# A change to a kernel

A Trainium2 kernel in raw Bass. Each change is traced through the code before it is run; then its result is given, and at the end why.

## The inputs

The reference program's inputs, by name, type and shape:

~~~text
x: float32 [16, 512, 128]
adj: float32 [512, 512]
L0_gnn_alpha_train: float32 [512]
L0_gnn_w: float32 [128, 128]
L0_gnn_d: float32 [128]
L0_gnn_fc_in_w: float32 [128, 128]
L0_gnn_fc_in_b: float32 [128]
L1_gnn_node_vec1: float32 [512, 10]
L1_gnn_node_vec2: float32 [10, 512]
L1_gnn_W: float32 [896, 128]
L1_gnn_b: float32 [128]
~~~

## The kernel

This version passes the check below. Parts that the changes do not touch are left out, as marked.

~~~python
import concourse.bass as bass
from concourse import mybir
from contextlib import ExitStack
from math import comb
def graph_resnorm_kernel(nc, x, xT, adj, alpha, wT, dvec, fcw, bin_, nv1T, nv2, W, bout, out):
    F32 = mybir.dt.float32
    F32R = mybir.dt.float32r
    ALU = mybir.AluOpType
    ACT = mybir.ActivationFunctionType
    AX = mybir.AxisListType
    P = nc.NUM_PARTITIONS
    B, N, D = x.shape
    NT = N // P
    GB = 4
    G = B // GB
    RANK = nv1T.shape[0]
    STEPS = 8
    DT = 1.0 / STEPS
    EPS = 1e-5
    I3 = J3 = 3
    NP5 = 5
    PW = 3 * D
    NV = 4
    ctx = ExitStack()
    with ctx:
        def sb(name, shape, dt=F32):
            return ctx.enter_context(nc.sbuf_tensor(name, shape, dt))
        def pb(name, shape, dt=F32):
            return ctx.enter_context(nc.psum_tensor(name, shape, dt))
        def sem(name):
            return ctx.enter_context(nc.semaphore(name))
        def f32(ap):
            return ap.bitcast(F32)
        ident = sb("ident", [P, P])
        identdt = sb("identdt", [P, P])
        TA = [[sb(f"A{k}T_{part}", [P, NT, N], F32R) for part in ("hi", "lo")] for k in (1, 2, 3)]
        RC = [sb(f"R_{part}", [P, I3, J3 * D], F32R) for part in ("hi", "lo")]
        WC = [sb(f"WP_{part}", [P, NP5 * D], F32R) for part in ("hi", "lo")]
        wp = sb("wp", [P, NP5, D])
        wp_more = sb("wp_more", [P, 2, D])
        bias_out = sb("bias_out", [P, 2, D])
        g_bias = sb("g_bias", [P, NT, D])
# ... lines 43 to 46 left out
        eps_c = sb("eps_c", [P, 1])
        x_in = sb("x_in", [P, GB, NT * D])
        xt_in = sb("xt_in", [P, GB, N])
        xs = [sb(f"x_{part}", [P, 2, NT, D], F32R) for part in ("hi", "lo")]
        yT = [[sb(f"y{i}T_{part}", [P, 2, N], F32R) for part in ("hi", "lo")] for i in range(I3)]
        Z0 = sb("Z0", [P, NT, GB, D])
        Z1 = sb("Z1", [P, NT, GB, D])
        Z2 = [sb(f"Z2_{part}", [P, NT, GB * D], F32R) for part in ("hi", "lo")]
        U = [sb(f"U_{part}", [P, NT, GB * D], F32R) for part in ("hi", "lo")]
        x2 = sb("x2", [P, NT, GB, D])
        x2T = [sb(f"x2T_{part}", [P, 2, GB, D], F32R) for part in ("hi", "lo")]
# ... lines 58 to 66 stand in the diff
        gcol = sb("gcol", [P, NT])
        ccol = sb("ccol", [P, NT])
        dcol = sb("dcol", [P, 2])
        wT_in = sb("wT_in", [P, D])
        wTs = sb("wTs", [P, D])
        fcw_in = sb("fcw_in", [P, D])
        b_in = sb("b_in", [P, 1])
        RF = sb("RF", [P, I3, J3, D])
# ... lines 75 to 77 left out
        Vs = [sb(f"V_{part}", [P, I3, NT, NV], F32R) for part in ("hi", "lo")]
# ... lines 79 to 86 left out
        adj_in = x2[:, :, :, :].rearrange("p t b d -> p t (b d)")
        A = Z0[:, :, :, :].rearrange("p t b d -> p t (b d)")
        As = U
        CP = Z1[:, :, :, :].rearrange("p t b d -> p (t b) d")[:, 0:STEPS + 1, :]
        relu = outb[:, 0, :, :].rearrange("p b d -> p (b d)")
        left = [pb(f"left{i}", [P, 512]) for i in range(2)]
        right = [pb(f"right{i}", [P, 512]) for i in range(2)]
# ... lines 94 to 102 stand in the diff
            sem, ("ident_step", "gate_exp", "gate_step", "d_step", "a_step"))
        a_high, a_low, at_turned, t_high, t_low, t_made = map(
            sem, ("a_high", "a_low", "at_turned", "t_high", "t_low", "t_made"))
        cp_made, cp_copied, fc_made, r_level, rc_high, rc_low = map(
            sem, ("cp_made", "cp_copied", "fc_made", "r_level", "rc_high", "rc_low"))
        q_made, q_scaled, q_turned, q_copied = map(sem, ("q_made", "q_scaled", "q_turned", "q_copied"))
# ... lines 109 to 116 left out
        xs_high, xs_low, xts_high, xts_low = map(sem, ("xs_high", "xs_low", "xts_high", "xts_low"))
        y_made, o1_made, o2_made, left_drained, yT_high = map(
            sem, ("y_made", "o1_made", "o2_made", "left_drained", "yT_high"))
        right_made, inner_mid, inner_base, inner_low = map(
            sem, ("right_made", "inner_mid", "inner_base", "inner_low"))
        u_high, u_low, base_full = map(sem, ("u_high", "u_low", "base_full"))
        ln1_stat, ln1_root, ln1_norm, x2_ready, turn_made, x2T_high, x2T_low = map(
            sem, ("ln1_stat", "ln1_root", "ln1_norm", "x2_ready", "turn_made", "x2T_high", "x2T_low"))
        wide_made, mixed, tail_taken, adapt_sum, res_full, ln2_stat, ln2_root, ln2_norm, out_ready = map(
# ... lines 126 to 161 stand in the diff
        def left_use(stage, g):
            if isinstance(g, int) and g == 0:
                return left_uses(FIRST).index(stage)
            per = len(left_uses(STEADY))
            order = LAST if isinstance(g, int) and g == G else STEADY
            return per * g + (left_uses(FIRST).__len__() - per + left_uses(order).index(stage))
        def left_bank(stage, g):
# ... lines 169 to 174 stand in the diff
            return pe.matmul(bank, weights[1], moving[0], start=False, stop=last)
        def run(engine, stages):
            for stage in FIRST:
                if stage[0] in stages:
                    stages[stage[0]](0, *stage[1:])
            with engine.Fori(1, G) as g:
                for stage in STEADY:
                    if stage[0] in stages:
                        stages[stage[0]](g, *stage[1:])
            for stage in LAST:
                if stage[0] in stages:
                    stages[stage[0]](G, *stage[1:])
# ... lines 187 to 191 left out
        def _(sp):
            def load(g, b):
                n = GB * g + b
                if not (isinstance(g, int) and g == 0):
                    sp.wait_ge(inner_base, NT * GB * g + NT * (b + 1 - GB))
                sp.dma_start(x_in[:, b, :], x_v[:, bass.ds(n, 1), :].squeeze(1)).then_inc(x_loaded[b], 16)
                sp.dma_start(xt_in[:, b, :], xT_v[:, bass.ds(n, 1), :].squeeze(1)).then_inc(xt_loaded[b], 16)
# ... lines 199 to 205 stand in the diff
                load(0, b)
            sp.dma_start(nv1_in[:, :, :], nv1T.rearrange("r (t p) -> r t p", t=NT)).then_inc(nv_loaded, 16)
            sp.dma_start(nv2_in[:, :], nv2).then_inc(nv_loaded, 16)
            w_rows = W.rearrange("(m d) e -> d m e", d=D)
            sp.dma_start(wp[:, 0:3, :], w_rows[:, 0:3, :]).then_inc(wp_loaded, 16)
            sp.dma_start(wp_more[:, :, :], w_rows[:, 3:5, :]).then_inc(wp_loaded, 16)
            sp.dma_start(wp[:, 3:5, :], w_rows[:, 5:7, :]).then_inc(wp_loaded, 16)
# ... lines 213 to 222 left out
            for i in range(2):
                sp.wait_ge(slot_free[i], 16 * (1 + G * NT // 2))
        @block.scalar
# ... lines 226 to 254 stand in the diff
            def soft(g, t):
                act.wait_ge(zneg_done, t + 1)
                nc.scalar.activation(prob[:, 0, :], relu[:, :], ACT.Exp, bias=zneg[:, t:t + 1],
                                     accum_out=zsum[:, t:t + 1]).then_inc(z_exp, 1)
                act.wait_ge(zrec_done, t + 1)
                nc.scalar.activation(prob[:, 1, :], prob[:, 0, :], ACT.Copy, scale=zrec[:, t:t + 1],
                                     accum_out=a1[:, t:t + 1]).then_inc(a_done, 1)
            def wp_high(g):
                act.wait_ge(wp_step, 2)
                nc.scalar.activation(WC[0][:, :], wp[:, :, :].rearrange("p m d -> p (m d)"),
                                     ACT.Copy).then_inc(wc_high, 1)
            def split_x(g, b):
# ... lines 267 to 273 stand in the diff
                n = GB * g + b
                act.wait_ge(xt_loaded[b], 16 * g + 16)
                if not (isinstance(n, int) and n < 2):
                    act.wait_ge(right_made, NT * (n - 1))
# ... lines 278 to 284 stand in the diff
            def inner(g, b, t):
                at = NT * (GB * g + b) + t
                act.wait_ge(right_made, at + 1)
                bank = right[t % 2]
                nc.scalar.activation(Z2[0][:, t, b * D:(b + 1) * D], bank[:, 2 * D:3 * D],
                                     ACT.Copy)
                nc.scalar.activation(Z1[:, t, b, :], bank[:, D:2 * D], ACT.Copy).then_inc(inner_mid, 1)
            def outer1(g, t):
                act.wait_ge(left_drained, left_use(("O1", t), g) + 1)
                nc.scalar.activation(U[0][:, t, :], Z1[:, t, :, :].rearrange("p b d -> p (b d)"),
                                     ACT.Copy).then_inc(u_high, 1)
# ... lines 296 to 303 stand in the diff
                                            scale=ln["r"][:, u % 2, b:b + 1])
            def scale1(g, u):
                act.wait_ge(ln1_norm, NORM * (NT * (g - 1) + u + 1))
                for b in range(GB):
                    last = scale(LN[0], b, u, x2[:, u, b, :], x2[:, u, b, :])
                last.then_inc(x2_ready, 1)
            def turned(g, u):
# ... lines 311 to 314 left out
            def mix(g, u, half):
                at = 2 * (NT * (g - 1) + u) + half
# ... lines 317 to 319 left out
                for m, factor in enumerate((a1, a2)):
                    last = nc.scalar.activation(adapt[:, m, :, :], tail_v[:, :, m * D:(m + 1) * D],
                                                ACT.Copy, scale=factor[:, u:u + 1])
                last.then_inc(tail_taken, 1)
            def scale2(g, u):
                act.wait_ge(ln2_norm, NORM * (NT * (g - 1) + u + 1))
                act.wait_ge(slot_free[u % 2], 16 * (NT // 2 * (g - 1) + u // 2 + 1))
# ... lines 327 to 335 stand in the diff
            nc.gpsimd.memset(ident[:, :], 0.0).then_inc(ident_step, 1)
            nc.gpsimd.memset(eps_c[:, :], EPS).then_inc(ident_step, 1)
            pool.wait_ge(ident_step, 2)
            nc.gpsimd.affine_select(out=ident[:, :], in_=ident[:, :], compare_op=ALU.not_equal, fill=1.0,
                                    base=0, pattern=[[-1, P]], channel_multiplier=1).then_inc(ident_step, 1)
# ... lines 341 to 350 left out
            def split_x(g, b):
# ... lines 352 to 356 left out
            def split_xT(g, b):
                n = GB * g + b
                pool.wait_ge(xts_high, n + 1)
                nc.gpsimd.tensor_tensor(yT[0][1][:, b % 2, :], xt_in[:, b, :], f32(yT[0][0][:, b % 2, :]),
                                        ALU.subtract).then_inc(xts_low, 1)
            def outer1(g, t):
# ... lines 363 to 376 stand in the diff
                pool.wait_ge(tail_taken, at + 1)
                nc.gpsimd.tensor_tensor(adapt[:, 0, :, :], adapt[:, 0, :, :], adapt[:, 1, :, :],
                                        ALU.add).then_inc(adapt_sum, 1)
                pool.wait_ge(adapt_sum, at + 1)
                pool.wait_ge(mixed, MIX * (at + 1))
                nc.gpsimd.tensor_tensor(r, r, adapt[:, 0, :, :], ALU.add).then_inc(res_full, 1)
            run(pool, {"W": mix, "wp": wp_low, "splitx": split_x, "splitxT": split_xT, "O1": outer1, "base": base})
# ... lines 384 to 389 stand in the diff
            dve.wait_ge(w_loaded, 16)
            v.tensor_scalar(wTs[:, :], wT_in[:, :], dcol[:, 1:2], DT, ALU.mult, ALU.mult).then_inc(d_step, 1)
            dve.wait_ge(gate_exp, 1)
            v.tensor_scalar(esum[:, :, 1], esum[:, :, 0], 1.0, None, ALU.add).then_inc(gate_step, 1)
            dve.wait_ge(gate_step, 1)
            v.reciprocal(esum[:, :, 2], esum[:, :, 1]).then_inc(gate_step, 1)
            dve.wait_ge(gate_step, 2)
# ... lines 397 to 450 stand in the diff
                dve.wait_ge(v_step, 3 * r + 2)
                v.tensor_tensor(Vs[1][:, r, :, :], V[:, :, NV * r:NV * r + NV], f32(Vs[0][:, r, :, :]),
                                ALU.subtract).then_inc(v_step, 1)
            def power3(g, mt):
                dve.wait_ge(t_high, 2 * NT + mt + 1)
                v.tensor_tensor(TA[2][1][:, mt, :], wide[:, mt % 2, :], f32(TA[2][0][:, mt, :]),
                                ALU.subtract).then_inc(t_low, 1)
                if mt == 0:
# ... lines 459 to 472 left out
                    for k in range(STEPS + 1):
                        src = turn[:, D + STEPS - k:D + STEPS - k + 1]
# ... lines 475 to 477 left out
            def vec(g, r):
                dve.wait_ge(v_made, r + 1)
                made = turn[:, 256 + 64 * r:256 + 64 * r + NT * NV].rearrange("p (t c) -> p t c", t=NT)
# ... lines 481 to 486 left out
            def vecT(g):
# ... lines 488 to 491 left out
            def bias_part(g):
                dve.wait_ge(gb_made, 1)
                v.tensor_copy(g_bias[:, :, :].rearrange("p t d -> p (t d)"), wide[:, 1, :]).then_inc(gb_copied, 1)
            def soft(g, t):
# ... lines 496 to 502 left out
                v.tensor_scalar(zneg[:, t:t + 1], zmax[:, t:t + 1], -1.0, None, ALU.mult).then_inc(zneg_done, 1)
                dve.wait_ge(z_exp, t + 1)
                v.reciprocal(zrec[:, t:t + 1], zsum[:, t:t + 1]).then_inc(zrec_done, 1)
            def coef(g):
                dve.wait_ge(bout_loaded, 16)
                dve.wait_ge(a_done, NT)
# ... lines 509 to 515 stand in the diff
            def inner(g, b, t):
                at = NT * (GB * g + b) + t
                bank = right[t % 2]
                dve.wait_ge(inner_mid, at + 1)
                v.tensor_tensor(Z0[:, t, b, :], bank[:, 0:D], x_in[:, b, t * D:(t + 1) * D],
                                ALU.add).then_inc(inner_base, 1)
                v.tensor_tensor(Z2[1][:, t, b * D:(b + 1) * D], bank[:, 2 * D:3 * D],
                                f32(Z2[0][:, t, b * D:(b + 1) * D]), ALU.subtract).then_inc(inner_low, 1)
            def outer1(g, t):
                dve.wait_ge(o1_made, NT * (g - 1) + t + 1)
                dve.wait_ge(inner_mid, NT * GB * g)
                z1 = Z1[:, t, :, :].rearrange("p b d -> p (b d)")
                v.tensor_tensor(z1, left_bank(("O1", t), g)[:, :], z1, ALU.add).then_inc(left_drained, 1)
            def stats(ln, src, u, step, at):
# ... lines 530 to 561 stand in the diff
                dve.wait_ge(o2_made, q + 1)
                dve.wait_ge(base_full, q + 1)
                v.tensor_tensor(x2[:, u, :, :].rearrange("p b d -> p (b d)"), left_bank(("O2", u), g)[:, :],
                                Z0[:, u, :, :].rearrange("p b d -> p (b d)"), ALU.add).then_inc(left_drained, 1)
            def stat1(g, u):
                dve.wait_ge(left_drained, left_use(("O2", u), g) + 1)
                stats(LN[0], x2[:, u, :, :], u, ln1_stat, STAT * (NT * (g - 1) + u))
            def norm1(g, u):
                q = NT * (g - 1) + u
                dve.wait_ge(ln1_root, q + 1)
                rsqrt(LN[0], u, ln1_norm, NORM * q)
            def turned(g, u):
                dve.wait_ge(x2T_high, NT * (g - 1) + u + 1)
                v.tensor_tensor(x2T[1][:, u % 2, :, :].rearrange("p b d -> p (b d)"), turn[:, :],
                                f32(x2T[0][:, u % 2, :, :].rearrange("p b d -> p (b d)")),
                                ALU.subtract).then_inc(x2T_low, 1)
# ... lines 578 to 583 stand in the diff
                    dve.wait_ge(mixed, MIX * at + n)
                    v.scalar_tensor_tensor(r, wide[:, :, n * D:(n + 1) * D], factor[:, u:u + 1], r,
                                           ALU.mult, ALU.add).then_inc(mixed, 1)
            def stat2(g, u):
                q = NT * (g - 1) + u
                dve.wait_ge(res_full, 2 * (q + 1))
                stats(LN[1], res[:, u % 2, :, :], u, ln2_stat, STAT * q)
            def norm2(g, u):
# ... lines 592 to 598 stand in the diff
        @block.tensor
        def _(pe):
            pe.wait_ge(d_step, 2)
# ... lines 602 to 637 stand in the diff
                    pe.wait_ge(rc_high, 1)
                if mt >= 2:
                    pe.wait_ge(t_low, 2 * NT + mt - 1)
                power(3, mt, wide[:, mt % 2, :])
            def vec(g, r):
# ... lines 643 to 647 left out
                src, cols, mats = (1, 2, TA[0]) if r == 0 else (r - 1, NV, TA[2])
# ... lines 649 to 656 left out
            def vecT(g):
# ... lines 658 to 662 left out
            def bias_part(g):
# ... lines 664 to 668 left out
            def soft(g, t):
# ... lines 670 to 673 left out
                pe.matmul(tail[:, :], nv1_in[:, t, :], nv2_in[:, :], start=True, stop=True).then_inc(z_made, 1)
            def left_free(stage, g):
                use = left_use(stage, g)
                if isinstance(use, int) and use < 2:
                    return
                pe.wait_ge(left_drained, use - 1)
# ... lines 680 to 687 stand in the diff
                                     [a[:, kt, :] for a in TA[i - 1]], kt == 0, kt == NT - 1)
                    last.then_inc(y_made, 1)
                return stage
            def inner(g, b, t):
                at = NT * (GB * g + b) + t
# ... lines 693 to 695 left out
                if isinstance(g, int) and b == 0 and t == 0:
                    pe.wait_ge(rc_low, 1)
                if not (isinstance(at, int) and at < 2):
                    pe.wait_ge(inner_low, at - 1)
                for i in range(I3):
                    last = three(pe, right[t % 2][:, 0:J3 * D], [a[:, b % 2, t * P:(t + 1) * P] for a in yT[i]],
                                 [a[:, i, :] for a in RC], i == 0, i == I3 - 1)
# ... lines 703 to 714 stand in the diff
                    last.then_inc(made, 1)
                return stage
            def turned(g, u):
                q = NT * (g - 1) + u
                pe.wait_ge(x2_ready, q + 1)
                for b in range(GB):
                    last = pe.transpose(turn[:, b * P:(b + 1) * P], x2[:, u, b, :], ident[:, :])
                last.then_inc(turn_made, 1)
            def mix(g, u, half):
                q = NT * (g - 1) + u
                pe.wait_ge(x2T_low, q + 1)
                if u or half:
                    pe.wait_ge(mixed, MIX * (2 * q + half))
                    pe.wait_ge(tail_taken, 2 * q + half)
                if u == 0 and half == 0:
                    pe.wait_ge(wc_low, 1)
                for t in range(2):
                    weights = [a[:, u % 2, 2 * half + t, :] for a in x2T]
# ... lines 733 to 739 stand in the diff
           L1_gnn_node_vec1, L1_gnn_node_vec2, L1_gnn_W, L1_gnn_b):
    import numpy as np
    import concourse.bacc as bacc
    from concourse.bass_utils import run_bass_kernel_spmd
    B, N, D = x.shape
    T = 4
# ... lines 746 to 770 left out
~~~

## The check

Each version is built for the chip and then run in the instruction-level simulator with its race detector on. The run must end, and the outputs must be finite and agree with the reference within bounds. A version can fail by a data race, a semaphore race, a deadlock, NaN or inf, wrong values, a read of memory that it has not written, or a refusal by the build. The simulator fills memory that was never written with NaN and refuses most reads of bytes that still belong to an earlier tile. The race detector takes semaphore waits and drains, with what follows from them, as order. Queue order serves between TensorE's matmuls and transposes, except in the row-tile case below; on another engine it does not order a compute instruction's write after an earlier compute instruction's read, whatever the distance. It also counts as data races, when nothing orders them, two engines on one PSUM bank and 32-partition quadrant, reads included; two matmuls from different row tiles of one tiling mode into one bank and quadrant; and two Pool instructions in which different Q7 cores both read or both write the same 16 partitions, the cores being counted from each operand's start partition. A wait on an engine's compute instruction covers its earlier compute instructions. Most reads of SBUF or PSUM bytes last written under another tensor's name are refused, padding included.

## Change 1, to the kernel above

~~~diff
--- before.py
+++ after.py
@@ -58,9 +58,8 @@
         res = sb("res", [P, 2, GB, D])
         adapt = sb("adapt", [P, 2, 2, D])
         outb = sb("outb", [P, 2, GB, D])
-        LN = [dict({"st": sb(f"st{l}", [P, 2, GB, 6])},
-                   **{name: sb(f"{name}{l}", [P, 2, GB]) for name in (
-                       "msum", "mdif", "m2", "mean", "within", "between", "ve", "sd", "r0", "q", "q2", "r", "nb")})
+        LN = [dict({"st": sb(f"st{l}", [P, 2, GB, 6]), "mv": sb(f"mv{l}", [P, 2, GB, 2])},
+                   **{name: sb(f"{name}{l}", [P, 2, GB]) for name in ("sd", "r0", "q", "q2", "r", "nb")})
               for l in (1, 2)]
         alpha_in = sb("alpha_in", [P, NT])
         esum = sb("esum", [P, NT, 4])
@@ -94,9 +93,11 @@
         turn = pb("turn", [P, 512])
         wide = pb("wide", [P, 2, 512])
         tail = pb("tail", [P, 512])
+        A2_BANKS = [right[0][:, :], right[1][:, :], wide[:, 0, :], wide[:, 1, :]]
         tail_v = tail[:, :].rearrange("p (t c) -> p t c", t=2)
-        adj_loaded, w_loaded, d_loaded, fcw_loaded, b_loaded = map(
-            sem, ("adj_loaded", "w_loaded", "d_loaded", "fcw_loaded", "b_loaded"))
+        adj_loaded = [sem(f"adj_loaded{t}") for t in range(NT)]
+        w_loaded, d_loaded, fcw_loaded, b_loaded = map(
+            sem, ("w_loaded", "d_loaded", "fcw_loaded", "b_loaded"))
         alpha_loaded, nv_loaded, wp_loaded, bout_loaded = map(
             sem, ("alpha_loaded", "nv_loaded", "wp_loaded", "bout_loaded"))
         ident_step, gate_exp, gate_step, d_step, a_step = map(
@@ -126,36 +127,40 @@
             sem, ("wide_made", "mixed", "tail_taken", "adapt_sum", "res_full", "ln2_stat", "ln2_root", "ln2_norm", "out_ready"))
         slot_free = [sem(f"slot_free{i}") for i in range(2)]
         MIX = 3
-        STAT = 4
+        STAT = 2
         NORM = 5
-        FIRST = [("splitx", 0), ("splitxT", 0), ("y1", 0), ("splitx", 1), ("y1", 1), ("y2", 0),
-                 ("splitxT", 1), ("y2", 1), ("splitx", 2), ("R", 0, 0), ("R", 0, 1), ("R", 0, 2),
-                 ("R", 0, 3), ("splitxT", 2), ("y1", 2), ("splitx", 3), ("y2", 2), ("A3", 0),
-                 ("A3", 1), ("R", 1, 0), ("R", 1, 1), ("A3", 2), ("R", 1, 2), ("A3", 3),
-                 ("R", 1, 3), ("splitxT", 3), ("y1", 3), ("vec", 0), ("y2", 3), ("soft", 0),
-                 ("R", 2, 0), ("vec", 1), ("R", 2, 1), ("soft", 1), ("R", 2, 2), ("vec", 2),
-                 ("R", 2, 3), ("soft", 2), ("R", 3, 0), ("vecT",), ("R", 3, 1), ("soft", 3),
-                 ("wp",), ("R", 3, 2), ("g_bias",), ("R", 3, 3), ("coef",), ("base",)]
+        FIRST = [("splitx", 0), ("AT",), ("C34",), ("A",), ("y1", 0), ("A2", 0), ("C58",),
+                 ("A2", 1), ("Rsum",), ("splitx", 1), ("splitxT", 0), ("A2", 2), ("A2", 3),
+                 ("y1", 1), ("FC",), ("RC",), ("y2", 0), ("splitxT", 1), ("y2", 1), ("splitx", 2),
+                 ("R", 0, 0), ("R", 0, 1), ("R", 0, 2), ("R", 0, 3), ("splitxT", 2), ("y1", 2),
+                 ("splitx", 3), ("y2", 2), ("A3", 0), ("A3", 1), ("R", 1, 0), ("R", 1, 1),
+                 ("A3", 2), ("R", 1, 2), ("A3", 3), ("R", 1, 3), ("splitxT", 3), ("y1", 3),
+                 ("vec", 0), ("y2", 3), ("soft", 0), ("R", 2, 0), ("vec", 1), ("R", 2, 1),
+                 ("soft", 1), ("R", 2, 2), ("vec", 2), ("R", 2, 3), ("soft", 2), ("wp",),
+                 ("R", 3, 0), ("vecT",), ("soft", 3), ("R", 3, 1), ("gbias",), ("R", 3, 2),
+                 ("base", 0), ("coef",), ("R", 3, 3), ("base", 1), ("base", 2), ("base", 3)]
         STEADY = [("splitx", 0), ("O1", 0), ("O1", 1), ("splitx", 1), ("y1", 0), ("O1", 2),
-                  ("O1", 3), ("splitxT", 0), ("y2", 0), ("y1", 1), ("splitx", 2), ("O2", 0),
-                  ("splitxT", 1), ("y2", 1), ("stat1", 0), ("splitx", 3), ("O2", 1), ("norm1", 0),
-                  ("stat1", 1), ("O2", 2), ("norm1", 1), ("T", 0), ("R", 0, 0), ("stat1", 2),
-                  ("W", 0, 0), ("O2", 3), ("norm1", 2), ("W", 0, 1), ("R", 0, 1), ("stat1", 3),
-                  ("T", 1), ("R", 0, 2), ("stat2", 0), ("W", 1, 0), ("R", 0, 3), ("norm1", 3),
-                  ("splitxT", 2), ("y1", 2), ("norm2", 0), ("W", 1, 1), ("scale2", 0), ("y2", 2),
-                  ("R", 1, 0), ("T", 2), ("R", 1, 1), ("stat2", 1), ("W", 2, 0), ("R", 1, 2),
-                  ("norm2", 1), ("R", 1, 3), ("scale2", 1), ("splitxT", 3), ("y1", 3),
-                  ("W", 2, 1), ("y2", 3), ("R", 2, 0), ("T", 3), ("R", 2, 1), ("stat2", 2),
-                  ("R", 2, 2), ("W", 3, 0), ("norm2", 2), ("R", 2, 3), ("R", 3, 0), ("scale2", 2),
-                  ("R", 3, 1), ("R", 3, 2), ("R", 3, 3), ("W", 3, 1), ("base",), ("stat2", 3),
-                  ("norm2", 3), ("scale2", 3)]
-        LAST = [("O1", 0), ("O1", 1), ("O1", 2), ("O1", 3), ("O2", 0), ("stat1", 0), ("O2", 1),
-                ("norm1", 0), ("stat1", 1), ("T", 0), ("O2", 2), ("norm1", 1), ("W", 0, 0),
-                ("stat1", 2), ("T", 1), ("W", 0, 1), ("O2", 3), ("norm1", 2), ("stat2", 0),
-                ("stat1", 3), ("W", 1, 0), ("norm2", 0), ("T", 2), ("scale2", 0), ("W", 1, 1),
-                ("norm1", 3), ("stat2", 1), ("W", 2, 0), ("norm2", 1), ("T", 3), ("scale2", 1),
-                ("W", 2, 1), ("stat2", 2), ("W", 3, 0), ("norm2", 2), ("W", 3, 1), ("scale2", 2),
-                ("stat2", 3), ("norm2", 3), ("scale2", 3)]
+                  ("O1", 3), ("splitxT", 0), ("y2", 0), ("y1", 1), ("splitx", 2), ("splitxT", 1),
+                  ("O2", 0), ("stat1", 0), ("norm1", 0), ("y2", 1), ("scale1", 0), ("O2", 1),
+                  ("stat1", 1), ("norm1", 1), ("R", 0, 0), ("T", 0), ("scale1", 1), ("O2", 2),
+                  ("splitx", 3), ("stat1", 2), ("norm1", 2), ("W", 0, 0), ("R", 0, 1),
+                  ("scale1", 2), ("R", 0, 2), ("W", 0, 1), ("T", 1), ("stat2", 0), ("O2", 3),
+                  ("stat1", 3), ("norm1", 3), ("W", 1, 0), ("norm2", 0), ("R", 0, 3),
+                  ("scale2", 0), ("splitxT", 2), ("y1", 2), ("W", 1, 1), ("T", 2), ("scale1", 3),
+                  ("stat2", 1), ("y2", 2), ("W", 2, 0), ("norm2", 1), ("R", 1, 0), ("scale2", 1),
+                  ("R", 1, 1), ("W", 2, 1), ("T", 3), ("R", 1, 2), ("stat2", 2), ("W", 3, 0),
+                  ("norm2", 2), ("R", 1, 3), ("scale2", 2), ("splitxT", 3), ("y1", 3), ("W", 3, 1),
+                  ("y2", 3), ("stat2", 3), ("norm2", 3), ("R", 2, 0), ("scale2", 3), ("R", 2, 1),
+                  ("R", 2, 2), ("R", 2, 3), ("R", 3, 0), ("R", 3, 1), ("base", 0), ("R", 3, 2),
+                  ("base", 1), ("R", 3, 3), ("base", 2), ("base", 3)]
+        LAST = [("O1", 0), ("O1", 1), ("O1", 2), ("O1", 3), ("O2", 0), ("stat1", 0), ("norm1", 0),
+                ("O2", 1), ("scale1", 0), ("stat1", 1), ("norm1", 1), ("T", 0), ("O2", 2),
+                ("scale1", 1), ("stat1", 2), ("norm1", 2), ("W", 0, 0), ("T", 1), ("scale1", 2),
+                ("W", 0, 1), ("O2", 3), ("stat1", 3), ("W", 1, 0), ("norm1", 3), ("stat2", 0),
+                ("norm2", 0), ("T", 2), ("scale1", 3), ("W", 1, 1), ("scale2", 0), ("T", 3),
+                ("stat2", 1), ("W", 2, 0), ("norm2", 1), ("scale2", 1), ("W", 2, 1), ("stat2", 2),
+                ("W", 3, 0), ("norm2", 2), ("W", 3, 1), ("scale2", 2), ("stat2", 3), ("norm2", 3),
+                ("scale2", 3)]
         LEFT = ("y1", "y2", "O1", "O2")
         def left_uses(order):
             return [s[:2] for s in order if s[0] in LEFT]
@@ -169,6 +174,10 @@
             order = FIRST if isinstance(g, int) and g == 0 else \
                 LAST if isinstance(g, int) and g == G else STEADY
             return left[left_uses(order).index(stage) % 2]
+        def y_use(i, b, g):
+            order = FIRST if isinstance(g, int) and g == 0 else STEADY
+            ys = [s for s in order if s[0] in ("y1", "y2")]
+            return len(ys) * g + ys.index((f"y{i}", b))
         def three(pe, bank, weights, moving, first, last):
             pe.matmul(bank, weights[0], moving[0], start=first, stop=False)
             pe.matmul(bank, weights[0], moving[1], start=False, stop=False)
@@ -199,7 +208,9 @@
             def store(h, u):
                 sp.wait_ge(out_ready, NT * h + u + 1)
                 sp.dma_start(out_v[:, bass.ds(GB * h, GB), u, :], outb[:, u % 2, :, :]).then_inc(slot_free[u % 2], 16)
-            sp.dma_start(adj_in, adj.rearrange("(p t) m -> p t m", t=NT)).then_inc(adj_loaded, 16)
+            sp.dma_start(alpha_in[:, :], alpha.rearrange("(p t) -> p t", t=NT)).then_inc(alpha_loaded, 16)
+            for t in range(NT):
+                sp.dma_start(adj_in[:, t, :], adj.rearrange("(p t) m -> p t m", t=NT)[:, t, :]).then_inc(adj_loaded[t], 16)
             sp.dma_start(fcw_in[:, :], fcw).then_inc(fcw_loaded, 16)
             sp.dma_start(b_in[:, :], bin_.rearrange("(p a) -> p a", a=1)).then_inc(b_loaded, 16)
             for b in range(GB):
@@ -226,29 +237,32 @@
         def _(act):
             for dst, src, loaded in (
                     (wT_in[:, :], wT, w_loaded),
-                    (dcol[:, 0:1], dvec.rearrange("(p a) -> p a", a=1), d_loaded),
-                    (alpha_in[:, :], alpha.rearrange("(p t) -> p t", t=NT), alpha_loaded)):
+                    (dcol[:, 0:1], dvec.rearrange("(p a) -> p a", a=1), d_loaded)):
                 act.dma_start(dst, src).then_inc(loaded, 16)
             act.wait_ge(alpha_loaded, 16)
             nc.scalar.activation(esum[:, :, 0], alpha_in[:, :], ACT.Exp, scale=-1.0).then_inc(gate_exp, 1)
-            for n, (lo, hi, src) in enumerate(((1, 2, turn[:, 0:D]), (2, 3, turn[:, D:2 * D]),
-                                               (3, 5, turn[:, 2 * D:4 * D]), (5, 9, tail[:, :]))):
-                act.wait_ge(cp_made, n + 1)
+            def power_of_c(n, lo, hi, src):
+                act.wait_ge(cp_made, n)
                 nc.scalar.activation(CP[:, lo:hi, :].rearrange("p k d -> p (k d)"), src,
                                      ACT.Copy).then_inc(cp_copied, 1)
-            act.wait_ge(a_step, 2)
-            nc.scalar.activation(As[0][:, :, :], A, ACT.Copy).then_inc(a_high, 1)
+            power_of_c(1, 1, 2, turn[:, 0:D])
+            power_of_c(2, 2, 3, turn[:, D:2 * D])
+            def a_split(g):
+                for t in range(NT):
+                    nc.scalar.activation(As[0][:, t, :], A[:, t, :], ACT.Copy).then_inc(a_high, 1)
             def power_high(k, mt, bank):
                 nc.scalar.activation(TA[k - 1][0][:, mt, :], bank, ACT.Copy).then_inc(t_high, 1)
-            for mt in range(NT):
-                act.wait_ge(at_turned, mt + 1)
-                power_high(1, mt, (left + right)[mt][:, :])
-            for mt in range(NT):
+            def a_turned(g):
+                for mt in range(NT):
+                    act.wait_ge(at_turned, mt + 1)
+                    power_high(1, mt, (left + right)[mt][:, :])
+            def power2(g, mt):
                 act.wait_ge(t_made, mt + 1)
-                power_high(2, mt, (left + right)[mt][:, :])
-            act.wait_ge(r_level, STEPS + 1)
-            nc.scalar.activation(RC[0][:, :, :], RF[:, :, :, :].rearrange("p i j d -> p i (j d)"),
-                                 ACT.Copy).then_inc(rc_high, 1)
+                power_high(2, mt, A2_BANKS[mt])
+            def r_high(g):
+                act.wait_ge(r_level, STEPS + 1)
+                nc.scalar.activation(RC[0][:, :, :], RF[:, :, :, :].rearrange("p i j d -> p i (j d)"),
+                                     ACT.Copy).then_inc(rc_high, 1)
             def power3(g, mt):
                 act.wait_ge(t_made, NT + mt + 1)
                 power_high(3, mt, wide[:, mt % 2, :])
@@ -267,7 +281,7 @@
                 n = GB * g + b
                 act.wait_ge(x_loaded[b], 16 * g + 16)
                 if not (isinstance(n, int) and n < 2):
-                    act.wait_ge(y_made, 2 * n - 2)
+                    act.wait_ge(y_made, y_use(2, b - 2, g) + 1 if b >= 2 else 2 * n - 2)
                 nc.scalar.activation(xs[0][:, b % 2, :, :].rearrange("p t d -> p (t d)"), x_in[:, b, :],
                                      ACT.Copy).then_inc(xs_high, 1)
             def split_xT(g, b):
@@ -278,7 +292,7 @@
                 nc.scalar.activation(yT[0][0][:, b % 2, :], xt_in[:, b, :], ACT.Copy).then_inc(xts_high, 1)
             def y_high(i):
                 def stage(g, b):
-                    act.wait_ge(y_made, 2 * (GB * g + b) + i)
+                    act.wait_ge(y_made, y_use(i, b, g) + 1)
                     nc.scalar.activation(yT[i][0][:, b % 2, :], left_bank((f"y{i}", b), g)[:, :],
                                          ACT.Copy).then_inc(yT_high, 1)
                 return stage
@@ -296,8 +310,8 @@
             def root(ln, stat, made):
                 def stage(g, u):
                     act.wait_ge(stat, STAT * (NT * (g - 1) + u + 1))
-                    nc.scalar.activation(ln["sd"][:, u % 2, :], ln["ve"][:, u % 2, :],
-                                         ACT.Sqrt).then_inc(made, 1)
+                    nc.scalar.activation(ln["sd"][:, u % 2, :], ln["mv"][:, u % 2, :, 1], ACT.Sqrt,
+                                         bias=eps_c[:, :]).then_inc(made, 1)
                 return stage
             def scale(ln, b, u, dst, src):
                 return nc.scalar.activation(dst, src, ACT.Identity, bias=ln["nb"][:, u % 2, b:b + 1],
@@ -327,9 +341,12 @@
                 for b in range(GB):
                     last = scale(LN[1], b, u, outb[:, u % 2, b, :], res[:, u % 2, b, :])
                 last.then_inc(out_ready, 1)
-            run(act, {"A3": power3, "soft": soft, "wp": wp_high, "splitx": split_x, "splitxT": split_xT,
+            run(act, {"AT": a_turned, "A": a_split, "A2": power2, "RC": r_high,
+                      "C34": lambda g: power_of_c(3, 3, 5, turn[:, 2 * D:4 * D]),
+                      "C58": lambda g: power_of_c(4, 5, 9, tail[:, :]),
+                      "A3": power3, "soft": soft, "wp": wp_high, "splitx": split_x, "splitxT": split_xT,
                       "y1": y_high(1), "y2": y_high(2), "R": inner, "O1": outer1,
-                      "stat1": root(LN[0], ln1_stat, ln1_root), "norm1": scale1, "T": turned, "W": mix,
+                      "stat1": root(LN[0], ln1_stat, ln1_root), "scale1": scale1, "T": turned, "W": mix,
                       "stat2": root(LN[1], ln2_stat, ln2_root), "scale2": scale2})
         @block.gpsimd
         def _(pool):
@@ -363,14 +380,13 @@
                 pool.wait_ge(u_high, NT * (g - 1) + t + 1)
                 nc.gpsimd.tensor_tensor(U[1][:, t, :], Z1[:, t, :, :].rearrange("p b d -> p (b d)"),
                                         f32(U[0][:, t, :]), ALU.subtract).then_inc(u_low, 1)
-            def base(g):
+            def base(g, t):
                 if isinstance(g, int):
                     pool.wait_ge(gb_copied, 1)
-                pool.wait_ge(inner_base, NT * GB * (g + 1))
-                for t in range(NT):
-                    nc.gpsimd.tensor_tensor(
-                        Z0[:, t, :, :], Z0[:, t, :, :],
-                        g_bias[:, t, :].unsqueeze(1).to_broadcast([P, GB, D]), ALU.add).then_inc(base_full, 1)
+                pool.wait_ge(inner_base, NT * (GB * g + GB - 1) + t + 1)
+                nc.gpsimd.tensor_tensor(
+                    Z0[:, t, :, :], Z0[:, t, :, :],
+                    g_bias[:, t, :].unsqueeze(1).to_broadcast([P, GB, D]), ALU.add).then_inc(base_full, 1)
             def mix(g, u, half):
                 at = 2 * (NT * (g - 1) + u) + half
                 r = res[:, u % 2, 2 * half:2 * half + 2, :]
@@ -384,6 +400,9 @@
         @block.vector
         def _(dve):
             v = nc.vector
+            dve.wait_ge(ident_step, 3)
+            v.tensor_scalar(CP[:, 0, :], ident[:, :], 1.0, None, ALU.mult).then_inc(cp_copied, 1)
+            v.tensor_scalar(identdt[:, :], ident[:, :], DT, None, ALU.mult).then_inc(r_level, 1)
             dve.wait_ge(d_loaded, 16)
             v.tensor_scalar(dcol[:, 1:2], dcol[:, 0:1], 0.0, 1.0, ALU.max, ALU.min).then_inc(d_step, 1)
             dve.wait_ge(d_step, 1)
@@ -397,54 +416,57 @@
             v.tensor_scalar(gcol[:, :], esum[:, :, 2], 0.5 * DT, None, ALU.mult).then_inc(gate_step, 1)
             v.tensor_scalar(ccol[:, :], esum[:, :, 2], -0.5 * DT, 1.0 - DT, ALU.mult, ALU.add).then_inc(gate_step, 1)
             dve.wait_ge(gate_step, 4)
-            dve.wait_ge(adj_loaded, 16)
             for t in range(NT):
+                dve.wait_ge(adj_loaded[t], 16)
                 last = v.tensor_scalar(A[:, t, :].rearrange("p (b a) -> p b a", b=NT),
                                        adj_in[:, t, :].rearrange("p (a b) -> p b a", b=NT),
                                        gcol[:, t:t + 1], None, ALU.mult)
             last.then_inc(a_step, 1)
             dve.wait_ge(a_step, 1)
-            dve.wait_ge(ident_step, 3)
             for t in range(NT):
                 last = v.scalar_tensor_tensor(A[:, t, t * P:(t + 1) * P], ident[:, :], ccol[:, t:t + 1],
                                               A[:, t, t * P:(t + 1) * P], ALU.mult, ALU.add)
             last.then_inc(a_step, 1)
-            v.tensor_scalar(CP[:, 0, :], ident[:, :], 1.0, None, ALU.mult).then_inc(cp_copied, 1)
-            v.tensor_scalar(identdt[:, :], ident[:, :], DT, None, ALU.mult).then_inc(r_level, 1)
-            dve.wait_ge(a_high, 1)
-            v.tensor_tensor(As[1][:, :, :], A, f32(As[0][:, :, :]), ALU.subtract).then_inc(a_low, 1)
-            for mt in range(NT):
-                dve.wait_ge(t_high, mt + 1)
-                v.tensor_tensor(TA[0][1][:, mt, :], (left + right)[mt][:, :], f32(TA[0][0][:, mt, :]),
+            def a_turned(g):
+                for mt in range(NT):
+                    dve.wait_ge(t_high, mt + 1)
+                    v.tensor_tensor(TA[0][1][:, mt, :], (left + right)[mt][:, :], f32(TA[0][0][:, mt, :]),
+                                    ALU.subtract).then_inc(t_low, 1)
+            def a_split(g):
+                for t in range(NT):
+                    dve.wait_ge(a_high, t + 1)
+                    v.tensor_tensor(As[1][:, t, :], A[:, t, :], f32(As[0][:, t, :]),
+                                    ALU.subtract).then_inc(a_low, 1)
+            def power2(g, mt):
+                dve.wait_ge(t_high, NT + mt + 1)
+                v.tensor_tensor(TA[1][1][:, mt, :], A2_BANKS[mt], f32(TA[1][0][:, mt, :]),
                                 ALU.subtract).then_inc(t_low, 1)
-            dve.wait_ge(cp_copied, 5)
-            for p in range(1, STEPS):
-                dve.wait_ge(r_level, p)
-                for k in range(STEPS - p):
+            def r_sum(g):
+                dve.wait_ge(cp_copied, 5)
+                for p in range(1, STEPS):
+                    dve.wait_ge(r_level, p)
+                    for k in range(STEPS - p):
+                        acc = RF[:, k % I3, k // I3, :]
+                        last = v.scalar_tensor_tensor(acc, CP[:, p, :], DT * comb(k + p, k),
+                                                      identdt[:, :] if p == 1 else acc, ALU.mult, ALU.add)
+                    last.then_inc(r_level, 1)
+            def r_all(g):
+                dve.wait_ge(r_level, STEPS)
+                dve.wait_ge(fc_made, 3)
+                dve.wait_ge(q_made, 1)
+                for k in range(STEPS + 1):
+                    p = STEPS - k
                     acc = RF[:, k % I3, k // I3, :]
-                    last = v.scalar_tensor_tensor(acc, CP[:, p, :], DT * comb(k + p, k),
-                                                  identdt[:, :] if p == 1 else acc, ALU.mult, ALU.add)
+                    fc = wide[:, p // 4, (p % 4) * D:(p % 4 + 1) * D] if p < STEPS else turn[:, 0:D]
+                    if k == STEPS:
+                        last = v.tensor_copy(acc, fc)
+                    else:
+                        last = v.scalar_tensor_tensor(acc, fc, float(comb(STEPS, k)),
+                                                      acc if k < STEPS - 1 else identdt[:, :], ALU.mult, ALU.add)
                 last.then_inc(r_level, 1)
-            dve.wait_ge(r_level, STEPS)
-            dve.wait_ge(fc_made, 3)
-            dve.wait_ge(q_made, 1)
-            for k in range(STEPS + 1):
-                p = STEPS - k
-                acc = RF[:, k % I3, k // I3, :]
-                fc = wide[:, p // 4, (p % 4) * D:(p % 4 + 1) * D] if p < STEPS else turn[:, 0:D]
-                if k == STEPS:
-                    last = v.tensor_copy(acc, fc)
-                else:
-                    last = v.scalar_tensor_tensor(acc, fc, float(comb(STEPS, k)),
-                                                  acc if k < STEPS - 1 else identdt[:, :], ALU.mult, ALU.add)
-            last.then_inc(r_level, 1)
-            for mt in range(NT):
-                dve.wait_ge(t_high, NT + mt + 1)
-                v.tensor_tensor(TA[1][1][:, mt, :], (left + right)[mt][:, :], f32(TA[1][0][:, mt, :]),
-                                ALU.subtract).then_inc(t_low, 1)
-            dve.wait_ge(rc_high, 1)
-            v.tensor_tensor(RC[1][:, :, :], RF[:, :, :, :].rearrange("p i j d -> p i (j d)"),
-                            f32(RC[0][:, :, :]), ALU.subtract).then_inc(rc_low, 1)
+                dve.wait_ge(rc_high, 1)
+                v.tensor_tensor(RC[1][:, :, :], RF[:, :, :, :].rearrange("p i j d -> p i (j d)"),
+                                f32(RC[0][:, :, :]), ALU.subtract).then_inc(rc_low, 1)
             def vec_split(r):
                 dve.wait_ge(v_step, 3 * r + 1)
                 v.tensor_copy(Vs[0][:, r, :, :], V[:, :, NV * r:NV * r + NV]).then_inc(v_step, 1)
@@ -509,7 +531,7 @@
                 v.tensor_tensor(a2[:, :], a1[:, :], a1[:, :], ALU.mult).then_inc(coef_done, 1)
             def y_low(i):
                 def stage(g, b):
-                    dve.wait_ge(yT_high, 2 * (GB * g + b) + i)
+                    dve.wait_ge(yT_high, y_use(i, b, g) + 1)
                     v.tensor_tensor(yT[i][1][:, b % 2, :], left_bank((f"y{i}", b), g)[:, :],
                                     f32(yT[i][0][:, b % 2, :]), ALU.subtract).then_inc(left_drained, 1)
                 return stage
@@ -530,32 +552,24 @@
                 for b in range(GB):
                     last = v.bn_stats(ln["st"][:, u % 2, b, :], src[:, b, :])
                 last.then_inc(step, 1)
+                dve.wait_ge(ident_step, 3)
                 dve.wait_ge(step, at + 1)
-                s, st = u % 2, ln["st"][:, u % 2, :, :]
-                v.tensor_tensor(ln["msum"][:, s, :], st[:, :, 1], st[:, :, 4], ALU.add)
-                v.tensor_tensor(ln["mdif"][:, s, :], st[:, :, 1], st[:, :, 4], ALU.subtract)
-                v.tensor_tensor(ln["m2"][:, s, :], st[:, :, 2], st[:, :, 5], ALU.add).then_inc(step, 1)
-                dve.wait_ge(step, at + 2)
-                v.tensor_scalar(ln["mean"][:, s, :], ln["msum"][:, s, :], 0.5, None, ALU.mult)
-                v.tensor_scalar(ln["within"][:, s, :], ln["m2"][:, s, :], 1.0 / D, EPS, ALU.mult, ALU.add)
-                v.scalar_tensor_tensor(ln["between"][:, s, :], ln["mdif"][:, s, :], 0.25, ln["mdif"][:, s, :],
-                                       ALU.mult, ALU.mult).then_inc(step, 1)
-                dve.wait_ge(step, at + 3)
-                v.tensor_tensor(ln["ve"][:, s, :], ln["within"][:, s, :], ln["between"][:, s, :],
-                                ALU.add).then_inc(step, 1)
+                for b in range(GB):
+                    last = v.bn_aggr(ln["mv"][:, u % 2, b, :], ln["st"][:, u % 2, b, :])
+                last.then_inc(step, 1)
             def rsqrt(ln, u, step, at):
                 s = u % 2
-                v.reciprocal(ln["r0"][:, s, :], ln["sd"][:, s, :]).then_inc(step, 1)
+                r0, q, mv = ln["r0"][:, s, :], ln["q"][:, s, :], ln["mv"][:, s, :, :]
+                v.reciprocal(r0, ln["sd"][:, s, :]).then_inc(step, 1)
                 dve.wait_ge(step, at + 1)
-                v.tensor_tensor(ln["q"][:, s, :], ln["r0"][:, s, :], ln["r0"][:, s, :], ALU.mult).then_inc(step, 1)
+                v.scalar_tensor_tensor(q, mv[:, :, 1], EPS, r0, ALU.add, ALU.mult).then_inc(step, 1)
                 dve.wait_ge(step, at + 2)
-                v.scalar_tensor_tensor(ln["q2"][:, s, :], ln["q"][:, s, :], -0.5, ln["ve"][:, s, :],
-                                       ALU.mult, ALU.mult).then_inc(step, 1)
+                v.scalar_tensor_tensor(ln["q2"][:, s, :], q, -0.5, r0, ALU.mult, ALU.mult).then_inc(step, 1)
                 dve.wait_ge(step, at + 3)
-                v.scalar_tensor_tensor(ln["r"][:, s, :], ln["q2"][:, s, :], 1.5, ln["r0"][:, s, :],
+                v.scalar_tensor_tensor(ln["r"][:, s, :], ln["q2"][:, s, :], 1.5, r0,
                                        ALU.add, ALU.mult).then_inc(step, 1)
                 dve.wait_ge(step, at + 4)
-                v.scalar_tensor_tensor(ln["nb"][:, s, :], ln["mean"][:, s, :], -1.0, ln["r"][:, s, :],
+                v.scalar_tensor_tensor(ln["nb"][:, s, :], mv[:, :, 0], -1.0, ln["r"][:, s, :],
                                        ALU.mult, ALU.mult).then_inc(step, 1)
             def outer2(g, u):
                 q = NT * (g - 1) + u
@@ -578,6 +592,8 @@
             def mix(g, u, half):
                 at = 2 * (NT * (g - 1) + u) + half
                 r = res[:, u % 2, 2 * half:2 * half + 2, :]
+                if u >= 2 and half == 0:
+                    dve.wait_ge(out_ready, NT * (g - 1) + u - 1)
                 dve.wait_ge(wide_made, at + 1)
                 v.tensor_tensor(r, wide[:, :, 0:D], bias_out[:, :, :], ALU.add).then_inc(mixed, 1)
                 for n, factor in ((1, s1), (2, s2)):
@@ -592,7 +608,8 @@
                 q = NT * (g - 1) + u
                 dve.wait_ge(ln2_root, q + 1)
                 rsqrt(LN[1], u, ln2_norm, NORM * q)
-            run(dve, {"A3": power3, "vec": vec, "vecT": vecT, "g_bias": bias_part, "soft": soft,
+            run(dve, {"AT": a_turned, "A": a_split, "A2": power2, "Rsum": r_sum, "RC": r_all,
+                      "A3": power3, "vec": vec, "vecT": vecT, "gbias": bias_part, "soft": soft,
                       "coef": coef, "y1": y_low(1), "y2": y_low(2), "R": inner, "O1": outer1,
                       "O2": outer2, "stat1": stat1, "norm1": norm1, "T": turned, "W": mix,
                       "stat2": stat2, "norm2": norm2})
@@ -602,36 +619,41 @@
             pe.matmul(turn[:, 0:D], wTs[:, :], wT_in[:, :], start=True, stop=True).then_inc(cp_made, 1)
             pe.wait_ge(cp_copied, 2)
             pe.matmul(turn[:, D:2 * D], CP[:, 1, :], CP[:, 1, :], start=True, stop=True).then_inc(cp_made, 1)
-            pe.wait_ge(cp_copied, 3)
-            pe.matmul(turn[:, 2 * D:4 * D], CP[:, 2, :], CP[:, 1:3, :].rearrange("p k d -> p (k d)"),
-                      start=True, stop=True).then_inc(cp_made, 1)
-            pe.wait_ge(cp_copied, 4)
-            pe.matmul(tail[:, :], CP[:, 4, :], CP[:, 1:5, :].rearrange("p k d -> p (k d)"),
-                      start=True, stop=True).then_inc(cp_made, 1)
-            pe.wait_ge(a_step, 2)
-            for mt in range(NT):
-                for t in range(NT):
-                    last = pe.transpose((left + right)[mt][:, t * P:(t + 1) * P],
-                                        A[:, t, mt * P:(mt + 1) * P], ident[:, :])
-                last.then_inc(at_turned, 1)
-            pe.wait_ge(cp_copied, 5)
-            pe.wait_ge(fcw_loaded, 16)
-            for lo, hi, bank in ((0, 4, wide[:, 0, :]), (4, 8, wide[:, 1, :]), (8, 9, turn[:, 0:D])):
-                pe.matmul(bank, fcw_in[:, :], CP[:, lo:hi, :].rearrange("p k d -> p (k d)"),
-                          start=True, stop=True).then_inc(fc_made, 1)
-            pe.wait_ge(b_loaded, 16)
-            for p in range(STEPS + 1):
-                last = pe.matmul(turn[:, D + p:D + p + 1], CP[:, p, :], b_in[:, :], start=True, stop=True)
-            last.then_inc(q_made, 1)
+            def c34(g):
+                pe.wait_ge(cp_copied, 3)
+                pe.matmul(turn[:, 2 * D:4 * D], CP[:, 2, :], CP[:, 1:3, :].rearrange("p k d -> p (k d)"),
+                          start=True, stop=True).then_inc(cp_made, 1)
+            def c58(g):
+                pe.wait_ge(cp_copied, 4)
+                pe.matmul(tail[:, :], CP[:, 4, :], CP[:, 1:5, :].rearrange("p k d -> p (k d)"),
+                          start=True, stop=True).then_inc(cp_made, 1)
+            def a_turned(g):
+                pe.wait_ge(a_step, 2)
+                for mt in range(NT):
+                    for t in range(NT):
+                        last = pe.transpose((left + right)[mt][:, t * P:(t + 1) * P],
+                                            A[:, t, mt * P:(mt + 1) * P], ident[:, :])
+                    last.then_inc(at_turned, 1)
+            def fc(g):
+                pe.wait_ge(cp_copied, 5)
+                pe.wait_ge(fcw_loaded, 16)
+                pe.wait_ge(t_low, 2 * NT)
+                for lo, hi, bank in ((0, 4, wide[:, 0, :]), (4, 8, wide[:, 1, :]), (8, 9, turn[:, 0:D])):
+                    pe.matmul(bank, fcw_in[:, :], CP[:, lo:hi, :].rearrange("p k d -> p (k d)"),
+                              start=True, stop=True).then_inc(fc_made, 1)
+                pe.wait_ge(b_loaded, 16)
+                for p in range(STEPS + 1):
+                    last = pe.matmul(turn[:, D + p:D + p + 1], CP[:, p, :], b_in[:, :], start=True, stop=True)
+                last.then_inc(q_made, 1)
             def power(k, mt, bank):
                 for kt in range(NT):
+                    if k == 2 and mt == 0:
+                        pe.wait_ge(a_low, kt + 1)
                     last = three(pe, bank, [a[:, kt, mt * P:(mt + 1) * P] for a in As],
                                  [a[:, kt, :] for a in TA[k - 2]], kt == 0, kt == NT - 1)
                 last.then_inc(t_made, 1)
-            pe.wait_ge(a_low, 1)
-            pe.wait_ge(t_low, NT)
-            for mt in range(NT):
-                power(2, mt, (left + right)[mt][:, :])
+            def power2(g, mt):
+                power(2, mt, A2_BANKS[mt])
             def power3(g, mt):
                 if mt == 0:
                     pe.wait_ge(t_low, 2 * NT)
@@ -680,8 +702,8 @@
             def y(i):
                 def stage(g, b):
                     pe.wait_ge(xs_low, GB * g + b + 1)
-                    if isinstance(g, int) and b < 2:
-                        pe.wait_ge(t_low, NT + b + 1 if i == 1 else 2 * NT)
+                    if isinstance(g, int) and b == 0:
+                        pe.wait_ge(t_low, NT * i)
                     left_free((f"y{i}", b), g)
                     for kt in range(NT):
                         last = three(pe, left_bank((f"y{i}", b), g)[:, :], [a[:, b % 2, kt, :] for a in xs],
@@ -703,12 +725,12 @@
                 last.then_inc(right_made, 1)
             def outer(moving, made, name):
                 def stage(g, t):
-                    if name == "O1":
-                        pe.wait_ge(inner_low, NT * GB * g)
-                    else:
-                        pe.wait_ge(u_low, NT * g)
                     left_free((name, t), g)
                     for kt in range(NT):
+                        if t == 0 and name == "O1":
+                            pe.wait_ge(inner_low, NT * (GB * g - 1) + kt + 1)
+                        if t == 0 and name == "O2":
+                            pe.wait_ge(u_low, NT * (g - 1) + kt + 1)
                         last = three(pe, left_bank((name, t), g)[:, :],
                                      [a[:, kt, t * P:(t + 1) * P] for a in TA[2]],
                                      [a[:, kt, :] for a in moving], kt == 0, kt == NT - 1)
@@ -733,7 +755,8 @@
                     three(pe, wide[:, t, 0:PW], weights, [a[:, 0:PW] for a in WC], True, True)
                     last = three(pe, tail_v[:, t, :], weights, [a[:, PW:NP5 * D] for a in WC], True, True)
                 last.then_inc(wide_made, 1)
-            run(pe, {"A3": power3, "vec": vec, "vecT": vecT, "g_bias": bias_part, "soft": soft,
+            run(pe, {"C34": c34, "C58": c58, "AT": a_turned, "FC": fc, "A2": power2,
+                     "A3": power3, "vec": vec, "vecT": vecT, "gbias": bias_part, "soft": soft,
                      "y1": y(1), "y2": y(2), "R": inner, "O1": outer(Z2, o1_made, "O1"),
                      "O2": outer(U, o2_made, "O2"), "T": turned, "W": mix})
 def kernel(x, adj, L0_gnn_alpha_train, L0_gnn_w, L0_gnn_d, L0_gnn_fc_in_w, L0_gnn_fc_in_b,
~~~

### Trace

1. The diff, in order.
- LN drops `ve`, `mean` and others and gains `mv` [P,2,GB,2].
- `A2_BANKS` is right0, right1, wide0, wide1. `adj_loaded` becomes NT semaphores.
- `STAT` goes to 2. FIRST, STEADY and LAST are reordered, and set-up work moves into stages.
- `y_use` is new and feeds the `y_made` and `yT_high` waits and `split_x`.
- SP loads alpha first, then adj in four pieces.
- ACT: set-up copies become stages; the root takes `eps_c` as bias.
- Pool: `base` per t. DVE: ident work moves first, `bn_aggr` replaces arithmetic, rsqrt is rewritten, and mix gains an `out_ready` wait.
- PE: C34, C58, AT, FC and A2 become stages; y, O1 and O2 waits change.

2. Set-up counters. Can different increments meet `cp_copied`? DVE adds 1 for CP0 and ACT adds 1 for CP1. PE waits 2 before making `cp_made` 2, on which ACT's next copy depends, so both are needed. Values 3, 4, 5 follow serially. CP0 needs `ident_step` 3, which Pool gives after the affine_select.

3. Set-up order, looking for a cycle. PE: AT, C34, y1 0, A2 0, C58, A2 1, A2 2, A2 3, y1 1, FC. ACT: AT, C34, A, y1 0, A2 0, C58, A2 1. DVE: AT, A, y1 0, A2 0, A2 1, Rsum, A2 2, A2 3, y1 1, RC. Rsum waits `cp_copied` 5, given by ACT's C58, whose matmul sits after A2 0 on PE. FC waits `t_low` 8, given by DVE's A2 3. RC's high copy waits `r_level` 9 and its low part waits `rc_high` 1, in matching order. No cycle appears.

4. Set-up banks. A2 0 writes right0, which AT used. PE's y1 0 waited `t_low` 4, so all four AT drains are over. FC overwrites wide0/1 after `t_low` 8, when A2 is drained. R 0 0 writes right0 after y2 0's `t_low` 8 and `rc_low` 1. A in Z0 is read by ACT's `a_split` after `at_turned` 4, which follows `a_step` 2. DVE rewrites Z0 in inner only after `inner_mid`, which descends from PE's `a_low` 4. CP in Z1 is overwritten by ACT after `rc_low` 1, hence after FC and Rsum. These close.

5. `y_use`. FIRST gives y1 0, y1 1, y2 0, y2 1, y1 2, y2 2, y1 3, y2 3 at 0..7. STEADY gives y1 0, y2 0, y1 1, y2 1, and so on. `split_x` b=2 in group 0 waits 3, which is y2 0 finished; b=3 waits 4. In group g, b=0 waits 8g-2, which is y2 2 of the previous group in both orders. b=1 waits 8g. xs slots are safe.

6. Left banks: FIRST has 8 uses and STEADY 16, both even, so parity holds. `left_free` waits use-1, which covers the drain of use-2. DVE drains in the same order as PE fills.

7. LN statistics. `stats` increments twice, matching STAT=2. The variance from `bn_aggr` plus EPS is used in both the root and rsqrt: r = r0(1.5 - 0.5(v+EPS)r0²), as before. `eps_c` reaches ACT through DVE's `ident_step` 3. Can `bn_aggr` of u overwrite `mv` while the `nb` instruction of u-2 still reads it? For u=3 in STEADY, norm1 2 waits `ln1_root`, whose ACT instruction comes after scale1 1, which waited all five steps of norm1 1. For u=2, DVE's T 0 descends from scale1 0. LN2 closes alike: norm2 1 waits the root issued after scale2 0.

8. The single `turn` bank between transposes. PE's `turned` is `pe.wait_ge(x2_ready, q + 1)` followed by four transposes over all of `turn`. Readers are ACT's high copy and DVE's `v.tensor_tensor(x2T[1]..., turn[:, :], ...)`, which increments `x2T_low`. Nothing in PE's `turned` waits for `x2T_low`; the only such wait is in PE's mix: `pe.wait_ge(x2T_low, q + 1)`. So T u+1 is safe if W (u,0) stands before it on PE.
- STEADY: T0, W00, W01, T1, W10, W11, T2, W20, W21, T3, W30, W31. Every T follows the W of the tile before.
- LAST: T0, W00, T1, W01, W10, T2, W11, T3, W20. T1 and T2 are covered. T3 stands before W20.

9. Can another wait cover T3 in LAST? Take offsets from 4(g-1). PE between T2 and T3 has only W 1 1: `x2T_low` 2, `mixed` 3·3 = 9, `tail_taken` 3. `mixed` 9 is the end of DVE's W 1 0, and DVE's order is W10, norm1 3, stat2 0, norm2 0, T2, W11, so it precedes DVE's T2. T3's own wait is `x2_ready` 4, from ACT scale1 3. ACT runs T2 and then scale1 3, so ACT's read of `turn` is covered. scale1 3 waits `ln1_norm` for norm1 3, which DVE runs before T2. DVE's T2 read is therefore implied by none of them.

10. The left-out ACT `turned` lines cannot add this order: DVE's low part waits `x2T_high`, which that ACT stage gives. The PE lines of `turned` and of mix's waits are printed. DVE's subtraction waits for `x2T_high` 3, the same ACT event scale1 3 follows, so PE's transposes may write `turn` while or before DVE reads it. The old LAST had W 2 0 before T 3, which supplied `x2T_low` 3. The Trainium skill's PSUM page also says that a TensorE write and a VectorE read of one bank and quadrant together are a collision.

11. Remaining places. x2T slot 1 for T3 follows W 1 1 on PE, and `turn_made` carries that to ACT. The new `out_ready` waits (u=2 needs scale2 0, u=3 needs scale2 1) are met earlier in both lists. `base` t waits `inner_base` through R 3 t, which DVE has issued. O1's staged wait at kt=3 is 16g, and O2's is 4g; both cover all parts by the end of t=0.

12. Weighing. No cycle and no numeric fault was found. The unordered pair is the PE transpose of T 3 in LAST against DVE's read of `turn` for T 2. No semaphore chain orders it on any schedule, so the detector should report a data race in the tail of the run.

Verdict before the run: it fails with a data race (chance of passing: 5 in 100).

### Result

The version failed with a data race.

~~~text
PsumBankConflict: PSUM bank conflict (core 0): PE WRITE(turn) and the earlier DVE READ(turn) both use PSUM bank 4, partitions 0-31, and nothing orders them: the earlier instruction is DVE instruction #779 and engine PE is only synchronized with DVE instructions through #773.
Prior Instruction I-1964 : DVE TensorTensor wait:S[x2T_high]>=15 out=[dt.float32r@x2T_lo_set:[[1024, 128], [1, 512]]] in=[dt.float32@turn_set:[[512, 128], [1, 512]], dt.float32@x2T_hi_set:[[1024, 128], [1, 512]]] op=AluOpType.subtract  update:S[x2T_low]++1
Current Instruction I-3512 :  PE Matmult wait:S[x2_ready]>=16 out=[dt.float32@turn_set:[[512, 128], [1, 128]]] in=[dt.float32@ident_set:[[128, 128], [1, 128]], dt.float32@x2_set+1536:[[2048, 128], [1, 128]]] start_tensor_calc=True stop_tensor_calc=True is_transpose=True tile_size=(128, 128) tile_position=(0, 0) 
~~~

## Trying a fix

Steps 8 to 10 found this: `x2T_high` 15 marks DVE's T 2 in LAST (12 + 3), `x2_ready` 16 marks PE's T 3, both on `turn`, bank 4. A wait in PE's `turned` restores the missing `x2T_low` order whatever the list, keeping the new LAST.

~~~diff
--- before.py
+++ after.py
@@ -739,4 +739,6 @@
             def turned(g, u):
                 q = NT * (g - 1) + u
+                if u:
+                    pe.wait_ge(x2T_low, q)
                 pe.wait_ge(x2_ready, q + 1)
                 for b in range(GB):
~~~

For T 3 the new wait asks for `x2T_low` 15, DVE's T 2, which itself follows ACT's read. Tile 0 needs none: W 3 0 of the previous group precedes it on PE. DVE's T 2 depends only on stages listed before T 3, so no cycle appears. LAST's later slots of `res`, `mv` and `x2T` trace clean; the remaining risk is a fault in the unprinted lines of the tail. Chance of passing: 88 in 100.

The patched version passed the check.

The run confirms the repair; the patched version was not run on a chip. It cures the fault: elsewhere W u 0 already stands before the next T on PE, so the wait adds order only at T 3 in LAST, which now follows DVE's T 2 subtraction. The forecast's "W 3 0 of the previous group precedes it" fails for group 1, which has none; there `x2_ready`, through norm1 0, follows the set-up reads of `turn` on DVE.

## Why change 1 failed

The deciding rule is the check's, and the Trainium skill's PSUM page gives the hardware ground: two engines on one bank and quadrant need order, reads included. Before the change, W 2 0 stood ahead of T 3, so the `x2T_low` wait in PE's `mix` guarded the next tile's transposes. On a chip the read could also return wrong data, or `turn` could be overwritten before DVE had read it.

The trace in hindsight. Steps 8 to 10 decided it, and the message names the pair that they single out. Step 9 named norm1 3 as what `x2_ready` covers; ACT's scale1 3 also follows its stat2 0 root, so the cover reaches a little later, likely to the last `bn_aggr` of stat2 0 on DVE (#773), which still precedes the read. Step 10's "cannot" rests partly on left-out ACT lines: `dve.wait_ge(x2T_high, ...)` is printed, but the lines of ACT's `turned` are not, and a wait there behind the increment could have ordered the pair. The message rules that out. The readings on banks, counters and LN slots in steps 2 to 7 and 11 agree with the patched version, which passed with those lines and the stage orders unchanged.

To carry over. When a stage list is reordered, check for every reused PSUM bank that the next writer is ordered after each earlier access by another engine, by waits or drains that prove that access complete, such as a wait on its increment or on that of a later compute instruction of the same engine, in the last list as well as the steady one. Here that wait stood in a different stage, `mix`, which moved behind the next writer.
